# A change to a kernel

A Trainium2 kernel in raw Bass. Each change is traced through the code before it is run; then its result is given, and at the end why.

## The inputs

The reference program's inputs, by name, type and shape:

~~~text
x: float32 [3125, 256]
src: int32 [53125]
dst: int32 [53125]
edge_type_200: int32 [53125]
edge_weight: float32 [53125]
L0_gnn_Ws: float32 [4, 256, 64]
L0_gnn_bs: float32 [4, 64]
L0_gnn_aw: float32 [4, 129]
L0_gnn_ab: float32 [4]
L0_ffn_gate_w: float32 [256, 16]
L0_ffn_gate_b: float32 [16]
L0_ffn_w1: float32 [16, 256, 512]
L0_ffn_w2: float32 [16, 256, 512]
L0_ffn_w3: float32 [16, 512, 256]
L1_gnn_rel_emb: float32 [200, 256]
L1_gnn_weight_neighbor: float32 [256, 256]
L1_gnn_a: float32 [768, 1]
L1_gnn_W3: float32 [768, 768]
L1_gnn_loop_weight: float32 [256, 256]
L1_gnn_evolve_loop_weight: float32 [256, 256]
L1_ffn_attention_mask: float32 [8, 1, 1, 256]
L1_ffn_wr: float32 [256, 1]
L1_ffn_br: float32 [1]
L1_ffn_w1: float32 [256, 1024]
L1_ffn_b1: float32 [1024]
L1_ffn_w2: float32 [1024, 256]
L1_ffn_b2: float32 [256]
~~~

## The kernel

This version passes the check below. Parts that the changes do not touch are left out, as marked.

~~~python
from contextlib import ExitStack
import numpy as np
import concourse.bass as bass
from concourse import mybir
F32 = mybir.dt.float32
F32R = mybir.dt.float32r
BF16 = mybir.dt.bfloat16
I32 = mybir.dt.int32
U16 = mybir.dt.uint16
U8 = mybir.dt.uint8
ALU = mybir.AluOpType
ACT = mybir.ActivationFunctionType
AXX = mybir.AxisListType.X
N = 3125
E = 53125
D = 256
NT = 25
NP = NT * 128
NL = N - 24 * 128
EC = 416
# ... lines 21 to 35 stand in the diff
WEX = 3072
GW = 458
UT = 13
FH = 1024
ROWB = 5 * 128
FTW = 2 * 264
def constants():
    p = np.arange(128)
    f = np.arange(256)
    hj = np.arange(100)
    sel = np.zeros((128, 4))
    sel[hj, hj // 25] = 1
    c = {
        "ident": np.eye(128),
        "lowtri": (p[None, :] <= p[:, None]),
        "strict": (p[:, None] < p[None, :]),
        "ones": np.ones((128, 128)),
        "iota": np.broadcast_to(f, (128, 256)),
        "iotap": p[:, None],
        "minus_hi": -(p[:, None] % 25),
        "headsel": sel,
        "tile": np.arange(4)[None, :] * 128 + p[:, None],
        "dump": N + p[:, None] + DUMP * np.arange(4)[None, :],
        "minus_dump": -(N + p[:, None]),
        "valid": (np.arange(25)[None, :] * 128 + p[:, None] < N),
        "ids": (np.arange(2)[:, None] * NP + np.arange(25)[None, :] * 128).reshape(1, 50) + p[:, None] + 1,
        "tiles": np.broadcast_to(np.arange(50), (128, 50)),
        "down": np.broadcast_to(100 - f[:NX], (128, NX)),
        "below": np.broadcast_to(0.5 - 128 * f[:26], (128, 26)),
        "due": np.broadcast_to([sum(d <= g for d in DUE) for g in range(NG0)], (128, NG0)),
    }
    at, off = {}, 0
    for k, v in c.items():
        at[k] = (off, v.shape[1])
        off += v.shape[1]
    return np.concatenate([v.astype(np.float32) for v in c.values()], axis=1), at
CONST, CONST_AT = constants()
SP, POOL = "sp", "pool"
class Sem:
    def __init__(self, handle):
        self.h = handle
        self.n = 0
    def up(self, k):
        self.n += k
        return (self, self.n)
class Queue:
    def __init__(self, eng, sem):
        self.eng = eng
        self.sem = sem
        self.items = []
        self.swap = None
        self.linked = False
    def __call__(self, op, *args, after=(), sem=None, inc=1, **kw):
        sem = sem or self.sem
        after = [a for a in after if a is not None]
# ... lines 91 to 97 left out
        return self(self.eng.dma_start, out, in_, after=after, sem=sem, inc=16, **kw)
# ... lines 99 to 104 left out
        for op, args, kw, after, sem, inc in self.items if items is None else items:
# ... lines 106 to 115 left out
def pipeline(n, *stages):
    def step(s):
        for k in range(len(stages) - 1, -1, -1):
            if 0 <= s - k < n:
                stages[k](s - k)
    return [lambda s=s: step(s) for s in range(n + len(stages) - 1)]
def build(nc, A, out, upto=99):
    ctx = ExitStack()
    with ctx:
        nsem = [0]
        def sb(name, shape, dt=F32, cx=ctx):
            nsem[0] += 1
            return cx.enter_context(nc.sbuf_tensor(f"{name}_{nsem[0]}", shape, dt))
        def ps(name, shape, cx, dt=F32):
            nsem[0] += 1
            return cx.enter_context(nc.psum_tensor(f"{name}_{nsem[0]}", shape, dt))
# ... lines 132 to 142 left out
        vec, act, pe, pool, sp = nc.vector, nc.scalar, nc.tensor, nc.gpsimd, nc.sync
        V, S, T, P, Y = (Queue(e, sem(k)) for e, k in ((vec, "v"), (act, "s"), (pe, "t"), (pool, "p"), (sp, "y")))
# ... lines 145 to 150 left out
        def conditional(flag, ready, body):
# ... lines 152 to 161 left out
            for q, (items, s) in zip(everyone, kept):
# ... lines 163 to 172 left out
                q.items.append((run, (), {}, list(ready), None, -1))
# ... lines 174 to 177 left out
        ident = C("ident")
# ... lines 179 to 269 left out
        def prologue(front):
            FT, AS, eterm, smd = front["FT"], front["AS"], front["eterm"], front["smd"]
            ph = ExitStack()
            with ph:
# ... lines 274 to 354 left out
                def t_transpose(j):
                    for k in range(2):
                        bi_["tr", j] = T(pe.transpose, PT[:, j % 2, 128 * k:128 * k + 128], xn[:, j % 3, 128 * k:128 * k + 128],
                                         ident, after=[bi_["n", j], cst_in, bi_.get(("ev", j - 2))])
                def t_evac(j):
                    bi_["ev", j] = act_copy(xT[:, j % 3].rearrange("p k t -> p (k t)"), PT[:, j % 2, 0:256],
                                            bi_["tr", j], bi_.get(("mm", j - 3)))
                def t_matmul(j):
                    for k in range(2):
                        T(pe.matmul, PF[:, j % 4, 0:264], xT[:, j % 3, k, :], Wx[:, k, :], start=k == 0, stop=False,
                          after=[bi_["ev", j], bi_["wx"], bi_.get(("lo", j - 4))])
# ... lines 366 to 371 left out
                steps = pipeline(NT, lambda j: norm_stats(j, x_in[j], st), lambda j: norm_aggr(j, st), lambda j: norm_scale(j, st),
# ... lines 373 to 398 left out
                t = V(vec.scalar_tensor_tensor, jk[:, 0, :], b0[:, 0:EC], 0.0, b0[:, 1:EC + 1], ALU.add, ALU.is_gt,
# ... lines 400 to 468 left out
                V(vec.tensor_single_scalar, more[0:1, 0:1], vi[0:1, 1:2], 4 * NG0, ALU.is_gt)
# ... lines 470 to 474 left out
                jt = T(pe.transpose, PSA[0:4, 128:256], q[:, 0], ident, after=[jb])
# ... lines 476 to 521 left out
                for n, (a, tk) in enumerate(((1, t0), (0, t1), (3, t3), (2, t2))):
                    for g in range(4):
                        m = T(pe.transpose, PSB[:, 128 * g:128 * g + 128], RF[:, a, g, :], ident, after=[tk] + evs[-1:])
# ... lines 525 to 540 left out
        def gnn0_loop(front, bar):
            FT, AS, eterm, smd = front["FT"], front["AS"], front["eterm"], front["smd"]
            ph = ExitStack()
            with ph:
# ... lines 545 to 559 left out
                end = [NG0]
# ... lines 561 to 631 left out
                def combine(t):
                    k["cb", t] = T(pe.matmul, PC[:, t % 2, 0:260], U[:, t // 2 % 4, t % 2], FW[:, t // 2 % 4, t % 2], start=True, stop=True,
                                   after=[k["u", t // 2], k["sc", t // 2], k.get(("ev", t - 2))])
                def scatter(t):
                    k["ev", t] = act_copy(OUT[:, t % 8, :], PC[:, t % 2, 0:260], k["cb", t], k.get(("out", t - 8)))
                    k["out", t] = P(pool.indirect_dma_start, acc_d, bass.IndirectOffsetOnAxis(ap=idx[:, t:t + 1], axis=0), OUT[:, t % 8, :],
                                    None, compute_op=ALU.add, after=[k["ev", t], k["ix", t // 4], k.get(("out", t - 4)), *(front["zero"][t] if t < 4 else ())],
# ... lines 639 to 686 left out
                done = groups(0, NG0)
                conditional(more[0:1, 0:1], bar, lambda swap: groups(NG0, NG))
                return barrier() + done
        def x1_stage(mo, g1, bar):
            ph = ExitStack()
            with ph:
# ... lines 693 to 765 left out
                with fx:
# ... lines 767 to 784 left out
                    def add2(j):
                        n = 1 if j % 3 == 2 else 2
                        for c in range(n):
                            k["b", j] = T(pe.matmul, PS2[:, j % 3, 0:260], ident, A1[:, j % 3, c], start=c == 0, stop=c == n - 1,
# ... lines 789 to 803 left out
                    def transpose(j):
                        for c in range(2):
                            k["tr", j] = T(pe.transpose, PT[:, j % 4, 128 * c:128 * c + 128], xn[:, j, 128 * c:128 * c + 128], ident,
                                           after=[k["n", j], k.get(("lg", j - 4))])
                    def evac(j):
                        k["ev", j] = act_copy(xT[:, j % 3].rearrange("p k t -> p (k t)"), PT[:, j % 4, 0:256], k["tr", j], k.get(("mm", j - 3)))
                    def logits(j):
                        for c in range(2):
                            k["mm", j] = T(pe.matmul, PT[:, j % 4, 256:256 + NX], xT[:, j % 3, c, :], gw[:, c, :], start=c == 0, stop=c == 1,
                                           after=[k["ev", j], gw_in])
# ... lines 814 to 816 left out
                    def load_weights():
# ... lines 818 to 822 left out
                        k["wn"] = Y.dma(g1["WX"][:, :, 0:256], A["L1_gnn_weight_neighbor"].rearrange("(k p) c -> p k c", p=128), w_in)
# ... lines 824 to 843 left out
                    for s in range(-1, NT + 5):
# ... lines 845 to 851 left out
                        late(evac, s - 5)
# ... lines 853 to 879 left out
                PR = ps("pr", [128, 2, 512], ph)
                V(vec.tensor_scalar, w1[:, 7], C("valid"), -9000.0, 9000.0, ALU.mult, ALU.add, after=bar)
                WX, RP, s3b = g1["WX"], g1["RP"], g1["s3b"]
                done = [k["x", NT - 1], k["ev", NT - 1], k["b", NT - 1], k["mm", NT - 1], k["wa", 5]]
                def second_layer():
# ... lines 885 to 888 left out
                    for c in range(2):
                        T(pe.transpose, PR[:, 0, 200 * c:200 * c + 128], rel[:, 0, 128 * c:128 * c + 128], ident, after=[k["wn"], *done])
                        t = T(pe.transpose, PR[:, 0, 200 * c + 128:200 * c + 200], rel[0:72, 1, 128 * c:128 * c + 128], C("ident")[0:72, 0:72])
                    rt = act_copy(relT[:].rearrange("p c r -> p (c r)"), PR[:, 0, 0:400], t)
                    def rows_a():
                        for c in range(2):
                            T(pe.matmul, PR[:, 1, 0:256], relT[:, c, 0:128], WX[:, c, 0:256], start=c == 0, stop=c == 1, after=[rt, wx])
                    def rows_b():
                        for c in range(2):
                            T(pe.matmul, PR[0:72, 1, 256:512], relT[:, c, 128:200], WX[:, c, 0:256], start=c == 0, stop=c == 1, skip_group_check=True)
                    def scores():
                        for c in range(2):
                            T(pe.matmul, PR[:, 0, 0:200], wb[:, c], relT[:, c], start=c == 0, stop=c == 1, after=[wbt])
                    def results():
                        act_copy(RP[:, 0], PR[:, 1, 0:256], rs)
                        act_copy(RP[0:72, 1], PR[0:72, 1, 256:512])
                        act_copy(s3b[:], PR[:, 0, 0:200])
# ... lines 906 to 928 left out
                r(vec.tensor_scalar, ne[:, 4, 8:], ne[:, 0, 8:], 0.0, None, ALU.is_gt)
# ... lines 930 to 939 left out
                r(vec.tensor_tensor, rd[:], rw[:].unsqueeze(1).to_broadcast([MT, MT, 4]),
                  C("ident")[0:MT, 0:MT].unsqueeze(2).to_broadcast([MT, MT, 4]), ALU.mult)
# ... lines 942 to 993 left out
                for u in range(3):
                    mo["weights"](u, MT0)
                r(vec.tensor_tensor, ne[0:1, 5, 8:9], tbe[0:1, NX - 1:NX], ne[0:1, 0, 7 + NX:8 + NX], ALU.add)
                r(vec.tensor_scalar, more[0:1, 1:2], ne[0:1, 5, 8:9], float(MT0), None, ALU.is_gt)
# ... lines 998 to 1066 left out
        def relation_scores(g1, n, after):
            for _ in range(n):
                t = len(g1["s3"])
                if t < ET:
                    g1["s3"].append(V(vec.scalar_tensor_tensor, g1["jk"][:, t % 4], iota[:, 0:200], mcol[:, 2, t:t + 1], g1["s3b"][:],
                                      ALU.is_equal, ALU.mult, accum_out=g1["s3e"][:, t:t + 1],
                                      after=[*after, g1["s3"][t - 4] if t > 3 else None]))
        def experts(mo, g1, bar):
            ph = ExitStack()
            with ph:
# ... lines 1077 to 1092 left out
                end, part = [MT0], [lambda s: s]
# ... lines 1094 to 1151 left out
                def tokens(u):
                    if u < end[0]:
                        for c in range(2):
                            k["tx", u] = T(pe.transpose, PX[:, 128 * c:128 * c + 128], XG[:, u % 4, 128 * c:128 * c + 128], ident,
# ... lines 1156 to 1186 left out
                def hidden(u):
                    for c in range(4):
                        k["th", u] = T(pe.transpose, PHT[:, 128 * c:128 * c + 128], HH[:, u % 2, 128 * c:128 * c + 128], ident,
# ... lines 1190 to 1200 left out
                                                 start=c == 0 and a + b == 0, stop=c == 3 and a == 1)
                            k["om", u] = T(mul, after=[k["sd", u], k["sp", u], k["hl", u], k.get(("oe", u - 2))])
                    k["oe", u] = act_copy(OO[:, u % 4, :], PO[:, u % 2, 0:D], k["om", u], k.get(("sc", u - 4)))
                    k["sc", u] = P(pool.indirect_dma_start, y_d, bass.IndirectOffsetOnAxis(ap=sidx[:, u:u + 1], axis=0), OO[:, u % 4, :], None,
                                   bounds_check=2 * NP - 1, oob_is_err=False, after=[k["oe", u]], sem=ssm[u % 4], inc=16)
                def second_rows():
                    late = sb("late", [1, NG0], I32, ph)
                    new = sb("new", [1, NG, 4, 4], I32, ph)
                    last = sb("last", [1, ET], I32, ph)
                    def by_group(ap):
                        return ap.rearrange("o (g i) -> o g i", i=4)
                    V.linked = True
                    V(vec.tensor_tensor, late[:], jrows[:, JNODE, 0:4 * NG0:4], C("due", 1), ALU.is_lt, after=bar)
                    V(vec.tensor_reduce, more[0:1, 3:4], late[:], AXX, ALU.max)
                    V(vec.tensor_tensor, last[:, 0:ET - 1], jrows[:, JNODE, 1:ET], jrows[:, JNODE, 0:ET - 1], ALU.subtract)
                    V(vec.memset, last[:, ET - 1:ET], 1)
                    V(vec.tensor_scalar, more[0:1, 2:3], more[0:1, 0:1], 1, None, ALU.is_lt)
                    V(vec.tensor_tensor, last[:, 4 * NG0 - 1:4 * NG0], last[:, 4 * NG0 - 1:4 * NG0], more[0:1, 2:3], ALU.max)
                    V(vec.tensor_scalar, new[:, :, KS2], by_group(jrows[:, JNODE]), 3.0, None, ALU.mult)
                    V(vec.tensor_scalar, new[:, :, KAGG], by_group(jrows[:, JNODE]), float(GW), None, ALU.mult)
                    V(vec.tensor_scalar, new[:, :, KBANK], by_group(jrows[:, JBANK]), 512.0, None, ALU.mult)
                    V(vec.tensor_copy, new[:, :, KLAST], by_group(last[:]))
                    V(vec.tensor_copy, jrows[:].rearrange("o k t -> o (k t)"), new[:].rearrange("o g a i -> o (g a i)"))
                    V.linked = False
                def tiles(a, b, swap):
                    end[0], part[0] = b, swap
                    for u in range(a, a + 4):
                        gather(u)
                    for u in (a, a + 1):
                        split_a(u)
                        split_d(u)
                        split_p(u)
                        tokens(u)
                        tokens_lo(u)
                    place(a)
                    weights(a + 3, b)
                    weights(a + 4, b)
                    for u in range(a, b + 1):
                        if u < b:
                            up(u)
                            gate(u)
                            split_a(u + 2)
                            gate2(u)
                            split_d(u + 2)
                            gather(u + 4)
                            split_p(u + 2)
                        if u > a:
                            down(u - 1, lambda: place(u + 1))
                        else:
                            place(u + 1)
                        tokens(u + 2)
# ... lines 1252 to 1258 stand in the diff
                        weights(u + 5, b)
                    return [k["sc", u] for u in range(b - 4, b)]
                def rest(swap):
                    for u in range(MT0, MT0 + 3):
                        weights(u, MT)
                    return tiles(MT0, MT, swap)
                done = tiles(0, MT0, lambda s: s)
                conditional(more[0:1, 1:2], bar, rest)
                return barrier() + done
        def x2_stage(mo, g1, bar):
            ph = ExitStack()
            with ph:
                YB = sb("YB", [128, 4, 2, D], F32, ph)
                xn = sb("xn", [128, 3, D], F32, ph)
                TB = sb("TB", [128, 4, 258], F32, ph)
                s2f = sb("s2f", [128, 3, NT], F32, ph)
                PT = ps("pt", [128, 2, 512], ph)
                PF = ps("pf", [128, 3, 512], ph)
                ys, ts = sems(4, ph), sems(4, ph)
                prob, HT, s2p = mo["prob"], g1["HT"], g1["s2p"]
                k, st = {}, {}
                P(pool.memset, g1["AGG"][:], 0.0, after=bar)
                def load(j):
                    n = 128 if j < 24 else NL
                    k["ld", j] = Y.dma(YB[0:n, j % 4], y_d.rearrange("(c n) d -> n c d", c=2)[128 * j:128 * j + n], ys[j % 4], *bar,
                                       k.get(("x", j - 4)))
                def add(j, c):
                    n = 128 if j < 24 else NL
                    k["x", j] = V(vec.scalar_tensor_tensor, xs[0:n, j, :], YB[0:n, j % 4, c], prob[0:n, c, j:j + 1], xs[0:n, j, :],
                                  ALU.mult, ALU.add, after=[k["ld", j], k.get(("x", j))])
                def norm(j):
                    k["n", j] = normalize(xn[:, j % 3], j, st, k.get(("tr", j - 3)))
                def transpose(j):
                    for c in range(2):
                        k["tr", j] = T(pe.transpose, PT[:, j % 2, 128 * c:128 * c + 128], xn[:, j % 3, 128 * c:128 * c + 128], ident,
                                       after=[k["n", j], k.get(("ev", j - 2)), *bar])
                def evac(j):
                    k["ev", j] = act_copy(HT[:, :, 128 * j:128 * j + 128], PT[:, j % 2, 0:256].rearrange("p (k t) -> p k t", k=2), k["tr", j])
                def product(j):
                    for c in range(2):
                        k["mm", j] = T(pe.matmul, PF[:, j % 3, 0:258], HT[:, c, 128 * j:128 * j + 128], g1["WX"][:, c, :], start=c == 0,
                                       stop=c == 1, after=[k["ev", j], k.get(("tb", j - 3))])
                def table(j):
                    k["tb", j] = act_copy(TB[:, j % 4], PF[:, j % 3, 0:258], k["mm", j], k.get(("st", j - 4)), k.get(("s2", j - 4)))
                def store(j):
                    k["st", j] = Y.dma(tab_d[128 * j:128 * j + 128, :], TB[:, j % 4, 0:257], ts[j % 4], k["tb", j])
                    k["s2", j] = V(vec.tensor_copy, s2f[:, 0, j:j + 1], TB[:, j % 4, 257:258], after=[k["tb", j]])
                for f in pipeline(NT, load, lambda j: None, lambda j: add(j, 0), lambda j: add(j, 1), lambda j: norm_stats(j, [k["x", j]], st),
                                  lambda j: norm_aggr(j, st), lambda j: norm_scale(j, st), *[lambda j: None] * 2, norm, transpose,
                                  evac, product, table, store):
                    f()
# ... lines 1310 to 1316 left out
        def gnn1_loop(g1, ff, bar):
            ph = ExitStack()
            with ph:
# ... lines 1320 to 1322 left out
                RR = sb("RR", [128, NR, GW], F32, ph)
                TD = sb("TD", [128, 2, 200], F32, ph)
                OF = sb("OF", [128, 8, 128], F32, ph)
                LW = sb("LW", [128, 2, 2, D], F32, ph)
                zr = sb("zr", [128, GW], F32, ph)
# ... lines 1328 to 1331 left out
                PL = ps("pl", [128, 2, 512], ph)
                AGG, HT, s2p, s3e = (g1[n] for n in ("AGG", "HT", "s2p", "s3e"))
# ... lines 1334 to 1340 left out
                one = V(vec.memset, RR[:, :, GW - 1:GW], 1.0, after=bar)
# ... lines 1342 to 1344 left out
                x3 = x3_part(g1, ff, LW, lw_in, (PL, P2), ph, bar)
                early = x3["early"]
                end, sv = [NG0], [sev]
# ... lines 1348 to 1374 left out
                def alpha(g):
# ... lines 1376 to 1378 left out
                    def start():
                        k["sr", g] = V(vec.tensor_reduce, q[:, 0], P2[:, g % 2, 0:12].rearrange("p (i c) -> p i c", c=3), AXX, ALU.add,
                                       after=[k["s2", g], k.get(("of", 4 * g - 5))])
                        k["sg", g] = V(vec.tensor_tensor, q[:, 1], RR[:, w:w + 4, 256], s3e[:, 4 * g:4 * g + 4], ALU.add,
                                       after=[k["ga", 4 * g + i] for i in range(4)] + [g1["s3"][4 * g + 3]])
# ... lines 1384 to 1392 left out
                    return [start, total, leaky, inverse, ratio]
                def types(t):
                    if t >= 4 * end[0]:
                        return
                    o = RR[:, t % NR, 257:457]
                    if t % 2:
                        k["td", t] = S(act.activation, TD[:, t // 2 % 2], iota[:, 0:200], ACT.Abs, bias=mcol[:, 2, t:t + 1], scale=-1.0,
                                       after=[k.get(("ty", t - 4)), *bar])
                        k["ty", t] = S(act.activation, o, TD[:, t // 2 % 2], ACT.Relu, bias=1.0, scale=-1.0, after=[k["td", t], k.get(("acc", t - NR))])
                    else:
                        k["ty", t] = V(vec.tensor_scalar, o, iota[:, 0:200], mcol[:, 2, t:t + 1], None, ALU.is_equal,
                                       after=[k.get(("acc", t - NR)), *bar])
                def dsts(t):
                    if t < 4 * end[0]:
                        k["of", t] = V(vec.tensor_scalar, OF[:, t % 8], iota[:, 0:128], mcol[:, 0, t:t + 1], sc[:, (t // 4) % 2, 0, t % 4:t % 4 + 1],
                                       ALU.is_equal, ALU.mult, after=[k["al", t // 4], k.get(("acc", t - 8))])
                def accumulate(t):
                    if t % 4 == 0:
                        def ld():
                            if t == 0:
                                regs["b"] = [pe.alloc_register(f"qb{i}") for i in range(4)]
                            pe.reg_load(regs["b"], jr[0:1, t // 4, KBANK])
                            regs["k"] = [pe.snap(r, min_val=0, max_val=3 * 512) for r in regs["b"]]
                        T.own(ld)
                    def mm():
                        return pe.matmul(PA[:].rearrange("p b c -> p (b c)")[:, bass.ds(regs["k"][t % 4], GW)], OF[:, t % 8], RR[:, t % NR],
                                         start=False, stop=True, skip_group_check=True)
                    k["acc", t] = T(mm, after=[k["of", t], k["ty", t], za, one, k.get(("cl", t // 2 - 2))])
                def close_rows(g):
                    def ld():
                        if g == 0:
                            regs["e"] = [act.alloc_register(f"se{i}") for i in range(12)]
                        act.reg_load(regs["e"], jr[0:1, g, KBANK:KLAST + 1].rearrange("o a i -> o (a i)"))
                    S.own(ld, *bar)
                def close(p):
                    sev, v0 = sv[0], sv[0].n
                    free = [k["acc", 2 * p], k["acc", 2 * p + 1]], list(x3["read"])
                    def run():
                        for i in range(2):
                            t = (2 * p + i) % 4
                            with act.If_ne(regs["e"][8 + t], 0):
                                for x, n in [free[0][i], *free[1]]:
                                    act.wait_ge(x.h, n)
                                b = PA[:].rearrange("p b c -> p (b c)")[:, bass.ds(act.snap(regs["e"][t], min_val=0, max_val=3 * 512), GW)]
                                a = AGG[:].rearrange("p j c -> p (j c)")[:, bass.ds(act.snap(regs["e"][4 + t], min_val=0, max_val=(NT - 1) * GW), GW)]
                                act.activation(a, b, ACT.Copy).then_inc(sev.h, 1)
                                act.wait_ge(sev.h, v0 + 2 * i + 1)
                                act.activation(b, zr[:], ACT.Copy).then_inc(sev.h, 1)
                                act.wait_ge(sev.h, v0 + 2 * i + 2)
                            with act.Else():
                                act.sem_inc(sev.h, 2)
                            act.end_ifs()
                    S.own(run, z)
                    k["cl", p] = sev.up(4)
                def groups(a, b):
                    end[0] = b
                    for g in range(a, a + NB - 1):
                        load(g)
                    for t in range(4 * a, 4 * a + NR):
                        gather(t)
                    for t in range(4 * a, 4 * a + 8):
                        types(t)
                    for g in range(a, a + 3):
                        onehot(g)
                    dst_scores(a)
                    dst_scores(a + 1)
                    for f in alpha(a):
                        f()
                    for t in range(4 * a, 4 * a + 4):
                        dsts(t)
                    for g in range(a, b):
                        load(g + NB - 1)
                        start, total, leaky, inverse, ratio = alpha(g + 1)
                        dst_scores(g + 2)
                        start()
                        types(4 * g + 8)
# ... lines 1469 to 1474 stand in the diff
                        ratio()
                        relation_scores(g1, g % 2, bar)
                        early(g, V)
                        early(g, S)
                        accumulate(4 * g)
                        accumulate(4 * g + 1)
                        close_rows(g)
                        close(2 * g)
                        accumulate(4 * g + 2)
                        accumulate(4 * g + 3)
                        early(g, T)
                        types(4 * g + 9)
# ... lines 1487 to 1496 stand in the diff
                    return groups(NG0, NG)
                done = groups(0, NG0)
                conditional(more[0:1, 0:1], bar, rest)
                x3["closed"] = done
                return x3["finish"]()
        def x3_part(g1, ff, LW, lw_in, banks, cx, bar):
            CT = sb("CT", [128, 2, 256], F32, cx)
            XO = sb("XO", [128, XR, D], F32, cx)
            xn = sb("xn", [128, 4, 2, D], F32, cx)
            jk = sb("jk", [128, 3, D], F32, cx)
            dg = sb("dg", [128, 2, NT], F32, cx)
            rp1 = sb("rp1", [128, NT], F32, cx)
            wrb = sb("wrb", [128, D], F32, cx)
            AGG, RP, HT = g1["AGG"], g1["RP"], g1["HT"]
            ts, os_, ws = sems(4, cx), sem(), sem()
            Y.dma(wrb[:], A["L1_ffn_wr"].rearrange("d o -> (d o)").partition_broadcast(128), ws, *bar)
            w_in = Y.dma(ff["br"][:], A["L1_ffn_br"].partition_broadcast(128), ws, *bar)
            x3 = {"read": [], "closed": []}
            x3["n"] = 1
            k, last = {}, {}
            def bank(j):
                return banks[j % x3["n"]]
            def PL(j, c=slice(None)):
                return bank(j)[:, 0, c]
            def PR(j):
                return bank(j)[:, 1, 256:512]
            def keep(name, j, t):
                k[name, j] = last[name, j % x3["n"]] = t
            def prior(name, j):
# ... lines 1526 to 1531 stand in the diff
                PT = bank(j)[:, 1]
                act_copy(CT[:, j % 2, 0:128], PT[:, 0:128], k["tr", j], k.get(("mm", j - 2)))
                keep("ev", j, act_copy(CT[0:72, j % 2, 128:256], PT[0:72, 128:256]))
            def loops(j, c):
                k["pl", j] = T(pe.matmul, PL(j), HT[:, c, 128 * j:128 * j + 128], LW[:, c].rearrange("p a b -> p (a b)"), start=c == 0, stop=c == 1,
                               after=[*x3["closed"], lw_in, prior("lb", j)])
            def relations(j):
                T(pe.matmul, PR(j), ident, AGG[:, j, 0:256], start=True, stop=False, after=[k["ev", j], prior("rx", j)])
# ... lines 1540 to 1546 stand in the diff
                               after=[k["mm", j], k.get(("x", j - XR))]))
            def loop_a(j):
                k["la", j] = V(vec.scalar_tensor_tensor, XO[:, j % XR], PL(j, slice(0, 256)), dg[:, 0, j:j + 1], XO[:, j % XR], ALU.mult, ALU.add,
                               after=[k["rx", j], k["pl", j], k["dg", j]])
            def loop_b(j):
                keep("lb", j, V(vec.scalar_tensor_tensor, XO[:, j % XR], PL(j, slice(256, 512)), dg[:, 1, j:j + 1], XO[:, j % XR], ALU.mult, ALU.add,
                               after=[k["la", j]]))
            def stats(j):
                k["bs", j] = V(vec.bn_stats, bst[:, j, :], XO[:, j % XR], after=[k["lb", j]])
            def aggr(j):
                k["ag", j] = V(vec.bn_aggr, mv[:, j, :], bst[:, j, :], after=[k["bs", j]])
            def root(a, b):
                t = V(vec.tensor_scalar, rstd[:, a:b], mv[:, a:b, 1], 1e-5, None, ALU.add, after=[k["ag", b - 1]])
                k["sq", a] = S(act.activation, rstd[:, a:b], rstd[:, a:b], ACT.Sqrt, after=[t])
            def scale(a, b):
                t = V(vec.reciprocal, rstd[:, a:b], rstd[:, a:b], after=[k["sq", a]])
                V(vec.scalar_tensor_tensor, nmr[:, a:b], mv[:, a:b, 0], -1.0, rstd[:, a:b], ALU.mult, ALU.mult, after=[t])
                t = V(vec.tensor_scalar, rp1[:, a:b], rstd[:, a:b], 1.0, None, ALU.add)
                for j in range(a, b):
                    k["ln", j] = t
            def norm(j):
                k["n", j] = S(act.activation, xn[:, j % 4, 0], XO[:, j % XR], ACT.Identity, bias=nmr[:, j:j + 1], scale=rstd[:, j:j + 1],
                              after=[k["ln", j], k.get(("st", j - 4)), k.get(("w", j - 4))])
                k["x", j] = S(act.activation, xn[:, j % 4, 1], XO[:, j % XR], ACT.Identity, bias=nmr[:, j:j + 1], scale=rp1[:, j:j + 1])
            def store(j):
                r = 128 if j < NT - 1 else NL
                Y.dma(tn_d[128 * j:128 * j + 128, :], xn[:, j % 4, 0], ts[j % 4], k["n", j])
                k["st", j] = Y.dma(out["out"][128 * j:128 * j + r, :], xn[0:r, j % 4, 1], ts[j % 4], k["x", j])
            def weigh(j):
                k["w", j] = V(vec.scalar_tensor_tensor, jk[:, j % 3], xn[:, j % 4, 0], 1.0, wrb[:], ALU.mult, ALU.mult,
                              accum_out=ff["wt"][:, j:j + 1], after=[k["n", j], w_in, k.get(("w", j - 3))])
            plan = {}
            def at(q, g, f, *args):
                plan.setdefault((id(q), g), []).append((f, args))
            for j in range(EARLY):
                g = DUE[j]
                at(T, g, transpose, j)
                at(T, g, loops, j, 0)
                at(S, g + 1, evac, j)
                at(T, g + 1, loops, j, 1)
                at(V, g + 1, degree, j)
                at(T, g + 2, relations, j)
                at(V, g + 3, relu, j)
                at(V, g + 4, loop_a, j)
                at(V, g + 4, loop_b, j)
                at(V, g + 5, stats, j)
                at(V, g + 6, aggr, j)
            for a in range(0, 20, 5):
                g = DUE[a + 4] + 7
                at(V, g, root, a, a + 5)
                at(V, g + 1, scale, a, a + 5)
                for j in range(a, a + 5):
                    at(S, g + 2 + j - a, norm, j)
                    at(Y, g + 3 + j - a, store, j)
                    at(V, g + 3 + j - a, weigh, j)
            def early(g, q):
                for f, args in plan.get((id(q), g), ()):
                    f(*args)
                    if f in (transpose, relations, degree):
                        x3["read"] = [x for x in x3["read"] if x[0] is not q.sem] + [q.last()]
            def finish():
                for g in range(NG0, NG0 + 3):
                    early(g, V)
                root(20, EARLY)
                x3["n"] = 2
                for j in range(EARLY, NT):
                    transpose(j)
                    degree(j)
                evac(EARLY)
                scale(20, EARLY)
                for j in range(EARLY, NT):
                    relations(j)
                    relu(j)
                    loops(j, 0)
                    loops(j, 1)
                    if j + 1 < NT:
                        evac(j + 1)
# ... lines 1624 to 1630 stand in the diff
                root(EARLY, NT)
                scale(EARLY, NT)
                for j in range(EARLY, NT):
                    norm(j)
                    store(j)
                    weigh(j)
                stored = [k["st", j] for j in range(NT - 4, NT)]
                before = barrier() + stored
                def redo(swap):
                    for q in everyone:
                        q.own(lambda: None, *before)
                    k.clear()
# ... lines 1643 to 1652 stand in the diff
                            norm(j)
                            store(j)
                            weigh(j)
                conditional(more[0:1, 3:4], bar, redo)
                return barrier() + stored
            x3["early"], x3["finish"] = early, finish
            return x3
        def select(ff, bar):
            ph = ExitStack()
            with ph:
                wt, gidx, slot = ff["wt"], ff["gidx"], ff["slot"]
                fraw = sb("fraw", [128, 4096], F32, ph)
                fh, fl = ff["fh"], ff["fl"]
                s_ = sem()
                Y.dma(fraw[:, 0:2048].rearrange("p (k f) -> p k f", k=2), A["L1_ffn_w1"].rearrange("(k p) f -> p k f", p=128), s_, *bar)
                f_in = Y.dma(fraw[:, 2048:4096].rearrange("p (k f) -> p k f", k=8), A["L1_ffn_w2"].rearrange("(k p) f -> p k f", p=128), s_, *bar)
                s_ = sem()
                for c in range(8):
                    Y.dma(ff["b1"][:, c:c + 1], A["L1_ffn_b1"][128 * c:128 * c + 128].rearrange("(p o) -> p o", o=1), s_, *bar)
                b_in = Y.dma(ff["b2"][:], A["L1_ffn_b2"].partition_broadcast(128), s_, *bar)
                for c in range(4):
                    q = slice(1024 * c, 1024 * c + 1024)
                    t = act_copy(fh[:, q], fraw[:, q], f_in, *bar)
                    P(pool.tensor_tensor, fl[:, q], fraw[:, q], fh[:, q].bitcast(F32), ALU.subtract, after=[t])
                kb = sb("kb", [128, 2, NT], I32, ph)
                di = sb("di", [128, 8, NT], I32, ph)
                df = sb("df", [128, 8, NT], F32, ph)
                vv = sb("vv", [128, NT], F32, ph)
                ma = sb("ma", [128, 2, NT], F32, ph)
                ge = sb("ge", [128, 16, NT], F32, ph)
                cn = sb("cn", [128, 3, 16], F32, ph)
                PQ = ps("pq", [128, 2, 512], ph)
                above, alive = ma[:, 0], ma[:, 1]
                V.linked = True
                V(vec.tensor_scalar, wt[:], wt[:], ff["br"][:], None, ALU.add, after=bar)
                wi = wt[:].bitcast(I32)
                V(vec.tensor_scalar, kb[:, 0], wi, 31, 0x7FFFFFFF, ALU.arith_shift_right, ALU.bitwise_and)
                V(vec.tensor_tensor, kb[:, 1], wi, kb[:, 0], ALU.bitwise_xor)
                for r in range(8):
                    V(vec.tensor_scalar, di[:, r], kb[:, 1], 28 - 4 * r, 15, ALU.logical_shift_right, ALU.bitwise_and)
                V(vec.tensor_single_scalar, di[:, 0], di[:, 0], 8, ALU.bitwise_xor)
                V(vec.tensor_scalar, df[:], di[:], 1.0, None, ALU.add)
                V(vec.tensor_copy, alive, C("valid"))
                V(vec.memset, above, 0.0)
                for r in range(8):
                    V(vec.tensor_tensor, vv[:], df[:, r], alive, ALU.mult)
                    V(vec.scalar_tensor_tensor, vv[:], above, 17.0, vv[:], ALU.mult, ALU.add)
                    V(vec.tensor_tensor, ge[:], vv[:].unsqueeze(1).to_broadcast([128, 16, NT]),
                      iota[:, 1:17].unsqueeze(2).to_broadcast([128, 16, NT]), ALU.is_ge)
                    v = V(vec.tensor_reduce, cn[:, 0], ge[:], AXX, ALU.add)
                    t = T(pe.matmul, PQ[:, 0, 0:16], C("ones"), cn[:, 0], start=True, stop=True, after=[v])
                    V(vec.tensor_scalar, cn[:, 1], PQ[:, 0, 0:16], float(KK), None, ALU.is_ge, ALU.add, accum_out=cn[:, 2, 0:1], after=[t])
                    V(vec.tensor_scalar, alive, vv[:], cn[:, 2, 0:1], None, ALU.is_equal)
                    V(vec.tensor_scalar, above, vv[:], cn[:, 2, 0:1], None, ALU.is_gt)
# ... lines 1707 to 1749 left out
        def ffn(ff, bar):
            ph = ExitStack()
            with ph:
# ... lines 1753 to 1771 left out
                def tokens(u):
# ... lines 1773 to 1775 left out
                    for c in range(2):
                        t = T(pe.transpose, PX[:, u % 2, 128 * c:128 * c + r], XG[0:r, u, 128 * c:128 * c + 128], C("ident")[0:r, 0:r],
# ... lines 1778 to 1832 left out
        g1 = {"WX": sb("WX", [128, 2, 258]), "RP": sb("RP", [128, 2, D]), "s3b": sb("s3b", [128, 200]), "s3e": sb("s3e", [128, ET]),
# ... lines 1834 to 1838 left out
        if upto >= 2:
            bar = x1_stage(mo, g1, bar)
        if upto >= 3:
            bar = experts(mo, g1, bar)
        wx.close()
# ... lines 1844 to 1846 left out
        with hx:
            if upto >= 4:
                g1["HT"] = sb("HT", [128, 2, NP], F32, hx)
                g1["s2p"] = sb("s2p", [128, NT, 3], BF16, hx)
                g1["AGG"] = sb("AGG", [128, NT, GW], F32, hx)
                bar = x2_stage(mo, g1, bar)
            if upto >= 5:
                bar = gnn1_loop(g1, ff, bar)
# ... lines 1855 to 1865 left out
        if upto == 5:
            Y.dma(out["x3"], xs[:].rearrange("p j d -> p (j d)"), sem(), *bar)
# ... lines 1868 to 1907 left out
~~~

## The check

Each version is built for the chip and then run in the instruction-level simulator with its race detector on. The run must end, and the outputs must be finite and agree with the reference within bounds. A version can fail by a data race, a semaphore race, a deadlock, NaN or inf, wrong values, a read of memory that it has not written, or a refusal by the build. The simulator fills memory that was never written with NaN and refuses most reads of bytes that still belong to an earlier tile.

## Change 1, to the kernel above

~~~diff
--- before.py
+++ after.py
@@ -21,15 +21,15 @@
 ET = 440
 EP = 128 * EC + 128
 NG = ET // 4
-NG0 = 107
+NG0 = 102
 DUMP = N + 128
 PADID = 60000.0
 NX = 16
 MT = 64
-MT0 = 58
+MT0 = 50
 SPLIT = (12, 19, 22)
 BY_OTHERS = 10
-EARLY = 23
+EARLY = 22
 DUE = [int(4.365 * (j + 1) + 2) for j in range(EARLY)]
 XR = 10
 KK = 1561
@@ -1252,7 +1252,7 @@
                         if u < b:
                             hidden(u)
                         if b < MT:
-                            relation_scores(g1, 3, bar)
+                            relation_scores(g1, 4, bar)
                             if u == 20:
                                 second_rows()
                         tokens_lo(u + 2)
@@ -1469,6 +1469,9 @@
                         total()
                         types(4 * g + 10)
                         leaky()
+                        if g > a:
+                            close(2 * g - 1)
+                            x3["closed"] = [k["cl", 2 * g - 1]]
                         relation_scores(g1, 2, bar)
                         inverse()
                         onehot(g + 3)
@@ -1487,10 +1490,9 @@
                         for i in range(4):
                             dsts(4 * g + 4 + i)
                             gather(4 * g + NR + i)
-                        close(2 * g + 1)
                         types(4 * g + 11)
-                        x3["closed"] = [k["cl", 2 * g + 1]]
                         early(g, Y)
+                    close(2 * b - 1)
                     return [k["cl", 2 * b - 1], k["sr", b - 1]]
                 def rest(swap):
                     sv[0] = swap(sev)
@@ -1526,6 +1528,7 @@
                 return last.get((name, j % x3["n"]))
             def transpose(j):
                 PT = bank(j)[:, 1]
+                k["cl", j] = list(x3["closed"])
                 T(pe.transpose, PT[:, 0:128], AGG[:, j, 257:385], ident, after=[*x3["closed"], prior("ev", j), prior("rx", j)])
                 k["tr", j] = T(pe.transpose, PT[0:72, 128:256], AGG[:, j, 385:457], ident)
             def evac(j):
@@ -1540,7 +1543,7 @@
                 T(pe.matmul, PR(j), CT[:, j % 2, 0:128], RP[:, 0], start=False, stop=False)
                 k["mm", j] = T(pe.matmul, PR(j), CT[0:72, j % 2, 128:256], RP[0:72, 1], start=False, stop=True)
             def degree(j):
-                V(vec.tensor_scalar, dg[:, 0, j:j + 1], AGG[:, j, GW - 1:GW], 0.0, None, ALU.is_gt, after=x3["closed"])
+                V(vec.tensor_scalar, dg[:, 0, j:j + 1], AGG[:, j, GW - 1:GW], 0.0, None, ALU.is_gt, after=k["cl", j])
                 k["dg", j] = V(vec.tensor_scalar, dg[:, 1, j:j + 1], AGG[:, j, GW - 1:GW], 0.0, None, ALU.is_le)
             def relu(j):
                 keep("rx", j, V(vec.scalar_tensor_tensor, XO[:, j % XR], PR(j), 0.0, xs[:, j, :], ALU.max, ALU.add,
@@ -1624,7 +1627,7 @@
                         for i in range(20, EARLY):
                             norm(i)
                             store(i)
-                for f in pipeline(2, *[lambda j, f=f: f(EARLY + j) for f in (loop_a, loop_b, stats, aggr)]):
+                for f in pipeline(NT - EARLY, *[lambda j, f=f: f(EARLY + j) for f in (loop_a, loop_b, stats, aggr)]):
                     f()
                 for j in range(20, EARLY):
                     weigh(j)
@@ -1643,10 +1646,14 @@
                     last.clear()
                     for a in range(0, EARLY, 5):
                         b = min(a + 5, EARLY)
-                        for f in pipeline(b - a, *[lambda j, f=f: f(a + j) for f in (
-                                transpose, evac, relations, lambda j: loops(j, 0), lambda j: loops(j, 1), degree, relu, loop_a, loop_b, stats,
-                                aggr)]):
-                            f()
+                        for j in range(a, b):
+                            transpose(j)
+                            evac(j)
+                            relations(j)
+                            loops(j, 0)
+                            loops(j, 1)
+                            for f in (degree, relu, loop_a, loop_b, stats, aggr):
+                                f(j)
                         root(a, b)
                         scale(a, b)
                         for j in range(a, b):
~~~

### Trace

1. Hunks in order.
 - Constants: NG0 107→102, MT0 58→50, EARLY 23→22. DUE shrinks to 22 entries. The `more` thresholds become `4 * NG0` = 408 and 50.
 - `experts`: `relation_scores(g1, 4, bar)` instead of 3 (`s3e`, `jk`).
 - `groups`: `close(2 * g - 1)` and `x3["closed"]` move to after `leaky()` for g > a (`PA`, `AGG`, `sev`). A tail `close(2 * b - 1)` is added.
 - `transpose` stores `k["cl", j]`, and `degree` waits on it.
 - `finish`: the pipeline length becomes NT - EARLY = 3.
 - `redo`: the pipeline becomes straight order per j.

2. Relation scores. The loop `range(a, b + 1)` runs 51 times for b = 50, so 204 scores are issued, against 59·3 = 177 before. In `gnn1_loop`, at least 2 + g%2 are added per group. The first demand is `g1["s3"][4 * g + 3]` with index 7 at most in the first iteration, far below 204. In the extra groups, `alpha(102)` needs index 411. By iteration 100 the count is 204 + 101·2 + 50 = 456, capped at 440. The list is always ahead. `jk` slot t % 4 waits on score t-4. This closes.

3. Moved close: which registers does it read? `close_rows(g)` loads `regs["e"]` with group g immediately before `close(2 * g)`. At iteration 1, `close(1)` precedes `close_rows(1)`, so it reads group 0 with t = 2, 3. At iteration 50, `close(99)` reads group 49. After the loop, `close(203)` reads group 101. Its matmuls, acc 406 and 407, are already issued. `accumulate(4g+2)` waits on `cl` 2g-1, now issued earlier in the same iteration, and `accumulate(4g)` waits on `cl` 2g-2 from iteration g-1. Every token precedes its use, and S still takes the closes in the order 2g-2, 2g-1, 2g. This closes.

4. Does a moved close write AGG under a reader? It captures `list(x3["read"])`, which holds the last T and V read tokens up to iteration g-1. `early(g, T)` still sees `closed = cl 2g-1`, as before. `degree` at DUE+1 uses the list saved at DUE, issued earlier. `k` in `x3_part` is its own dictionary, so ("cl", j) collides with nothing. After `k.clear()` in `redo`, `transpose` precedes `degree`. In `finish`, the same holds. This closes.

5. The three-tile finish. EARLY = 22 gives j = 22, 23, 24. Banks are j % 2 with `prior` tokens. XO slots are 2, 3, 4. Slot 2 last held j = 12, whose `x` was issued at DUE[14]+7+2+2. The degree columns are per j. CT slot j % 2 waits on mm j-2. No fault in the printed lines.

6. The plan against the new NG0. DUE[21] = int(4.365·22 + 2) = int(98.03) = 98. For j = 21: transpose at 98, loops at 98 and 99, relations at 100, relu at 101, `loop_a` and `loop_b` at 102, stats at 103, aggr at 104. `groups(0, 102)` ends at g = 101. `finish` runs `early(g, V)` for 102, 103 and 104, which supplies the V leftovers.

7. Is anything non-V left beyond 101? For a = 15, g = DUE[19] + 7 = int(89.3) + 7 = 96. `at(S, g + 2 + j - a, norm, j)` for j = 19 lands on 102, `store` on Y at 103, and `weigh` on V at 103. `finish` runs only the V queue there. Therefore, outside `redo`, norm(19) and store(19) exist only if `rest` runs. Under NG0 = 107, they were at 102 and 103, inside the main loop.

8. Does `rest` run? The flag is `vi > 4 * NG0`, now 408. E = 53125 edges need at least 416 tiles of 128 (415·128 = 53120), and ET = 440 = 415 + 25 matches one partial tile per node tile. If `vi` counts these tiles, as its comparison with 4·NG0 indicates, the flag is set for every input. The lines forming `vi` are left out. With the flag set, norm(19) and store(19) do run, inside `groups(102, 110)`.

9. What else does `rest` do? `groups` calls `early(g, V)` for g = 102..109, with nothing printed in `rest` to disable it. At g = 102, V performs `loop_a(21)` and `loop_b(21)`. Then `finish()` is called unconditionally and executes `early(102, V)` again, so both are issued a second time. Are they idempotent? `loop_a` writes `XO[:, j % XR]` as `PL * dg[:, 0] + XO[:, j % XR]`, an in-place sum. `loop_b` does the same with dg[:, 1]. `relu(21)`, which resets the slot, ran once at 101. XO[:, 1] thus becomes relu + xs + 2·loop term. dg[:, 0] and dg[:, 1] are complementary, so one of the two loop products is counted twice in every row.

10. Was that so with the old constants? DUE[22] = int(102.395) = 102. Loops fell at 106, inside 0..106, while stats at 107 and aggr at 108 were the repeated ones. Those overwrite `bst` and `mv` from the same XO, so repetition was harmless. The new constants move the in-place additions into the repeated range.

11. Can something restore tile 21? stats(21) in `finish` at 103 reads the doubled XO, and norm(21) and store(21) then take it to `out` and `tn_d`. Only `redo` recomputes, through relu. It needs `more[3]`, some jrows node below the due count. At about 17.5 tiles per full node tile, a node tile closes near group 4.37(j+1). DUE sits at 4.365(j+1)+2, rounded down, about one to two groups later, so for evenly spread destinations the flag should stay clear. PL(21) in bank 0 is still intact at the second read, since no loops for another j are issued at 100 or later before `finish`. The values stay finite.

12. The experts side with MT0 = 50: `rest` issues weights(50..52) and then `tiles(50, 64)`. `second_rows` fires at u = 20 < 50. The hidden weight slots are not printed. No failure follows from the printed lines.

13. Weighing. The moved close and saved tokens are ordered. The decisive place is the plan at g = 102: with the extra groups taken, tile 21 adds its self-loop product twice, giving finite wrong rows 2688..2815. If they were not taken, norm(19) and store(19) would be absent, giving unwritten output or a stuck wait. The count of at least 416 tiles favours the taken path. The forecast is wrong values.

Verdict before the run: it gives wrong values (chance of passing: 7 in 100).

### Result

The version failed with a data race.

~~~text
PsumBankConflict: PSUM bank conflict (core 0): Activation READ(pl_272) and the earlier PE WRITE(pl_272) both use PSUM bank 7, partitions 0-31, and nothing orders them: the earlier instruction is PE instruction #5415 and engine Activation is only synchronized with PE instructions through #5411.
Prior Instruction I-59350 :  PE Matmult out=[dt.float32@pl_272_set+640:[[1024, 72], [1, 128]]] in=[dt.float32@cst_6_set:[[1052, 128], [1, 128]], dt.float32@AGG_254_set+11377:[[11450, 128], [1, 72]]] start_tensor_calc=True stop_tensor_calc=True is_transpose=True tile_size=(128, 128) tile_position=(0, 0)  update:S[t3]++1
Current Instruction I-33773 : ACT Activation wait:S[t3]>=4783 out=[dt.float32@CT_283_set:[[512, 128], [1, 128]]] in=[dt.float32@pl_272_set+512:[[1024, 128], [1, 128]], 0, 1, 0] func=ActivationFunctionType.Copy  update:S[s2]++1
~~~

## Trying a fix

In the message, the PE write is #5415. `AGG` offset 11377 = 24·458 + 385, so it is the second transpose of tile 24. The Activation read is `evac(22)`, synchronized through #5411, tile 22's second transpose. `EARLY = 22` leaves three tiles but two banks, so `transpose(24)` precedes `evac(22)`; `prior` returns tile 21's token. Step 5 missed this. `loops(24)` likewise precedes the `loop_b(22)` read, and the norms of 20 and 21 run twice under `if j + 1 < NT`. A repair must free each bank first and run the norms once; the finish order is where tokens are missing. Steps 7 and 9's leftovers at `NG0` need one place: `finish`, outside the conditional groups, for S, V and Y, including `store(18)`.

~~~diff
--- before.py
+++ after.py
@@ -1603,6 +1603,6 @@
                     at(Y, g + 3 + j - a, store, j)
                     at(V, g + 3 + j - a, weigh, j)
-            def early(g, q):
-                for f, args in plan.get((id(q), g), ()):
+            def early(g, q, stop=NG0):
+                for f, args in plan.get((id(q), g), ()) if g < stop else ():
                     f(*args)
                     if f in (transpose, relations, degree):
@@ -1610,8 +1610,9 @@
             def finish():
                 for g in range(NG0, NG0 + 3):
-                    early(g, V)
+                    for q in (S, V, Y):
+                        early(g, q, NG)
                 root(20, EARLY)
                 x3["n"] = 2
-                for j in range(EARLY, NT):
+                for j in range(EARLY, EARLY + 2):
                     transpose(j)
                     degree(j)
@@ -1623,10 +1624,16 @@
                     loops(j, 0)
                     loops(j, 1)
+                    loop_a(j)
+                    loop_b(j)
+                    if j + 2 < NT:
+                        transpose(j + 2)
+                        degree(j + 2)
                     if j + 1 < NT:
                         evac(j + 1)
+                    if j == EARLY:
                         for i in range(20, EARLY):
                             norm(i)
                             store(i)
-                for f in pipeline(NT - EARLY, *[lambda j, f=f: f(EARLY + j) for f in (loop_a, loop_b, stats, aggr)]):
+                for f in pipeline(NT - EARLY, *[lambda j, f=f: f(EARLY + j) for f in (stats, aggr)]):
                     f()
                 for j in range(20, EARLY):
~~~

`transpose(24)` now follows `evac(22)` and `relu(22)`, and `loops(24)` follows `loop_b(22)`, so `prior` returns the tokens of the tile that held the bank. Each norm, store and self-loop sum is issued once, whether or not the extra groups run. No wait points at a later instruction of its own queue, and no memory is added. The risk lies in left-out lines, above all the expert weight slots at `MT0 = 50` and the joining of `conditional`; a pass is somewhat likelier than not. Chance of passing: 72 in 100.

The patched version passed the check.

The run confirms the patched version as a whole; it was not run on a chip. The patch cures the bank reuse and keeps all three constants. In it, tile 24's transposes wait for tile 22's `relu`, and the leftovers of the plan run in `finish` alone. "Each norm, store and self-loop sum is issued once" is false of `redo`, which issues those of tiles 0 to 21 again after `relu` resets the slot. No run tested the `NG0` or norm hunks alone.

## Why change 1 failed

The rule that decides the case comes from the code: `prior` returns the last token recorded when it is called, so a rotation of two banks holds two unread tiles. The third may be issued only after the reads of the first. `EARLY = 23` protected these lines, since its two last tiles took different banks.

The same count hid the block under `if j + 1 < NT`, which ran once for two tiles and twice for three.

A planned step at or past `NG0` must be issued whether or not the extra groups run, and `loop_a` and `loop_b`, which add in place, must not be issued twice for a tile unless `relu` resets the slot in between. One place outside the conditional groups gives both. Under `NG0 = 107` only `stats` and `aggr`, which overwrite, would be repeated when the extra groups run.

A chip could be harmed (not run). Tile 24's transposes can overwrite tile 22's values before the copy. The Trainium skill's PSUM page also says that TensorE writing while ScalarE reads one bank and quadrant raises `PSUM_COLLISION`.

The trace in hindsight. Step 5 failed: "Banks are j % 2 with `prior` tokens" was accepted without asking when those tokens were recorded. The printed `for j in range(EARLY, NT):` over `transpose(j)`, with `evac(EARLY)` only after it, decides the point. The step also passed over the norms and stores under `if j + 1 < NT`. Step 4's "In `finish`, the same holds" covered only `degree`. Step 13 then named the wrong decisive place: the reported race lies in `finish`, not in the plan at g = 102, and the version failed with a data race, not with wrong values.

The second fault of steps 7 to 11 follows from the printed plan, but no run showed it alone. Step 7 left out `store(18)`, which also lands on group 102. That the flag is set rests on an inference about `vi`. Steps 3 and 6 recount correctly. The patched version keeps the moved close and passed, so that move was not the fault.

To carry over. When a constant changes how many tiles a tail loop handles, compare that count with the number of rotating PSUM banks. For each reuse, check that the token of the last read was recorded before the overwriting instruction was issued. Then check every branch that was meant to run once, and every planned step that falls past a moved boundary.
